# Decoder layer: causal self-attention, cross-attention and a routed sign-weight feed-forward

A Trainium2 kernel in raw Bass, and a series of changes to it. Each change is traced through the code, then its result is given.

The kernel runs a decoder layer in two phases on five hand-synchronised engine queues. The first phase walks 8 head groups by 4 token chunks: the tensor engine projects, scores, mixes and projects back, with operands split into high and low parts except for the scores, while the other engines rotate, mask, normalise and add into `resid`. The second phase walks 16 token tiles through `over_tiles`, a software pipeline in which step `i` handles tile `i` (flag `a`), `t1 = i - 1` (`b`), `t2 = i - 2` (`c`) and `t3 = i - 3` (`d`); steps 0 to 3 are peeled, steps 4 to 15 run in a `Fori` loop, and steps 16 to 18 drain the tail. The eight PSUM banks of `ps` are shared between stages and most SBUF buffers have one or two slots. In the second phase a hand-over is typically a semaphore that rises by a fixed amount per tile and is awaited at a count computed from the step index.

## The inputs

The reference program's inputs, by name, type and shape:

~~~text
x: float32 [32, 64, 512]
ctx_4096: float32 [32, 64, 512]
L0_attn_Wq: float32 [512, 4096]
L0_attn_Wk: float32 [512, 1024]
L0_attn_Wv: float32 [512, 1024]
L0_attn_Wo: float32 [4096, 512]
L0_attn_bo: float32 [512]
L0_xattn_Wq: float32 [64, 64]
L0_xattn_bq: float32 [64]
L0_xattn_Wk: float32 [64, 64]
L0_xattn_bk: float32 [64]
L0_xattn_Wv: float32 [64, 64]
L0_xattn_bv: float32 [64]
L0_xattn_Wo: float32 [64, 64]
L0_xattn_bo: float32 [64]
L0_ffn_weight: float32 [512, 512]
L0_ffn_bias: float32 [512]
L0_ffn_gate_w: float32 [8, 512]
L0_ffn_in_channel_scale: float32 [8, 512]
L0_ffn_out_channel_scale: float32 [8, 512]
~~~

## The kernel

This version passes the check below. Parts that the changes do not touch are left out, as marked.

~~~python
from contextlib import ExitStack
import concourse.bass as bass
import numpy as np
from concourse import mybir
ALU = mybir.AluOpType
ACT = mybir.ActivationFunctionType
AX_X = mybir.AxisListType.X
F32 = mybir.dt.float32
F32R = mybir.dt.float32r
P = 128
BANK = 512
B, T, C = 32, 64, 512
TOKENS = B * T
G, REP, D = 8, 4, 128
KT = C // P
CHUNK = 512
CHUNKS = TOKENS // CHUNK
PAIRS = CHUNK // P
TILES = TOKENS // P
GCOLS = (REP + 2) * D
XH, LH = 8, 64
E = 8
EPS = 1e-5
ATTN_SCALE = float(D) ** -0.5
CROSS_SCALE = float(LH) ** -0.5
MASKED = -1e38
PROJ_TILES = REP + 2
ROPE_TILES = REP + 1
COS, SIN, MASK, IDENT, CONSTS = 0, T, 2 * T, 3 * T, 3 * T + P
BANK_PROJ, BANK_SCORE, BANK_TURN, BANK_ACC = 0, 2, 4, 6
def decoder_layer(nc, x, ctx, wqkv, wo, attn_bo, consts, x_wq, x_bq, x_wk, x_bk, x_wv, x_bv,
                  x_wo, x_bo, f_w, f_bias, f_gate, f_in, f_out, out):
    outer = ExitStack()
    with outer:
        def sem(name):
            return outer.enter_context(nc.semaphore(name))
        def sb(stack, name, shape, dt=F32):
            return stack.enter_context(nc.sbuf_tensor(name, shape, dt))
        ps = outer.enter_context(nc.psum_tensor("ps", [P, 8, BANK], F32))
# ... lines 40 to 154 left out
        ALL = G * CHUNKS
        def over_groups(eng, iteration, finish):
            for c in range(CHUNKS):
                iteration(c, 0, c, c == 0, False)
            with eng.Fori(1, G - 1) as g:
                for c in range(CHUNKS):
                    iteration(g * CHUNKS + c, g, c, False, False)
            for c in range(CHUNKS):
                iteration(ALL - CHUNKS + c, G - 1, c, False, True)
            finish(ALL)
        PEEL, TAIL = 4, 3
        def over_tiles(eng, step):
            for i in range(PEEL):
                step(i, i % 2, True, i >= 1, i >= 2, i >= 3)
            with eng.Fori(0, (TILES - PEEL) // 2) as h:
                for odd in range(2):
                    step(h * 2 + (PEEL + odd), odd, True, True, True, True)
            for i in range(TILES, TILES + TAIL):
                step(i, i % 2, False, i < TILES + 1, i < TILES + 2, True)
        def score_columns(b, j):
            return (b // 2) * 4 + 2 * j + b % 2
        @block.sync
        def _(sp):
# ... lines 178 to 185 left out
            def load_wo(g):
                sp.wait_ge(w_low_done, g + 1)
                sp.dma_start(stage_wo, wo[g]).then_inc(wo_loaded, 16)
            def load_wqkv(g):
                sp.wait_ge(wo_low_done, g)
                sp.dma_start(stage[:, :, :], wqkv[g]).then_inc(wqkv_loaded, 16)
# ... lines 192 to 209 left out
            SMALL = 16 * 13
# ... lines 211 to 216 left out
            def step(i, odd, a, b, c, d):
                if a:
                    if not isinstance(i, int) or i >= 2:
                        sp.wait_ge(v_projected, i - 1)
                    sp.dma_start(ctx_t[:, odd, :], ct[i] if isinstance(i, int) else
                                 ctx[bass.ts(i, P), :]).then_inc(ctx_loaded[odd], 16)
                if d:
                    t = i - 3
                    sp.wait_ge(x3_done, t + 1)
                    sp.dma_start(ot[t] if isinstance(t, int) else out[bass.ts(t, P), :],
                                 final[:, 1 - odd, :]).then_inc(stored[1 - odd], 16)
# ... lines 228 to 231 left out
        def _(pe):
# ... lines 233 to 244 left out
            def project(j, c):
                acc = ps[:, BANK_PROJ + j % 2, :]
                cols = slice(j * D, (j + 1) * D)
                tok = slice(c * CHUNK, (c + 1) * CHUNK)
                for k in range(KT):
                    mm(acc, w_high[:, k, cols], x_high[:, k, tok], start=(k == 0), stop=False)
                    mm(acc, w_high[:, k, cols], x_low[:, k, tok], start=False, stop=False)
                    last = mm(acc, w_low[:, k, cols], x_high[:, k, tok], start=False, stop=(k == KT - 1))
                last.then_inc(projected, 1)
            def turn_probs(m):
                for h in range(2):
                    pe.wait_ge(normed, 2 * m + h + 1)
                    for q in range(2):
                        for j in range(2):
                            seg = (2 * h + q) * 4 + 2 * j
                            last = nc.tensor.transpose(
                                ps[:, BANK_TURN + h, (2 * q + j) * P:(2 * q + j + 1) * P],
                                prob[:, seg:seg + 2, :].rearrange("p a b -> p (a b)"), ident)
                    last.then_inc(pt_turned, 1)
            def mix(m, r):
                bank = (BANK_ACC, BANK_ACC + 1, BANK_TURN, BANK_TURN + 1)[r]
                pe.wait_ge(pt_low_done, 2 * m + r // 2 + 1)
                pe.wait_ge(v_low_done, m + 1)
                if r == 2:
                    pe.wait_ge(pt_low_done, 2 * m + 1)
                rhs_high = pt_high[:, r, :, :].rearrange("p a b -> p (a b)")
                rhs_low = pt_low[:, r, :, :].rearrange("p a b -> p (a b)")
                mm(ps[:, bank, :], v_high[:, r, :], rhs_high, start=True, stop=False)
                mm(ps[:, bank, :], v_high[:, r, :], rhs_low, start=False, stop=False)
                mm(ps[:, bank, :], v_low[:, r, :], rhs_high, start=False, stop=True).then_inc(mixed, 1)
            def out_project(m, r):
                pe.wait_ge(o_low_done, 4 * m + r + 1)
                if r >= 2:
                    pe.wait_ge(resid_added, 4 * m + r - 1)
                acc = ps[:, BANK_ACC + r % 2, :]
                for h in range(REP):
                    mm(acc, o_high[:, r % 2, h, :], wo_high[:, h, :], start=(h == 0), stop=False)
                    mm(acc, o_high[:, r % 2, h, :], wo_low[:, h, :], start=False, stop=False)
                    last = mm(acc, o_low[:, r % 2, h, :], wo_high[:, h, :], start=False, stop=(h == REP - 1))
                last.then_inc(out_projected, 1)
            def attention_a(m):
                if not isinstance(m, int) or m >= 1:
                    pe.wait_ge(o_low_done, 4 * m)
                turn_probs(m)
            def attention_b(m):
                if not isinstance(m, int) or m >= 1:
                    pe.wait_ge(resid_added, 4 * m)
                for r in range(PAIRS):
                    mix(m, r)
# ... lines 294 to 335 left out
            def finish(n):
                m = n - 1
                attention_a(m)
                attention_b(m)
                for r in range(PAIRS):
                    out_project(m, r)
# ... lines 342 to 344 left out
            pe.wait_ge(blocks_loaded, 16 * 8)
            pe.wait_ge(sign_step, 3 * KT)
            def step(i, odd, a, b, c, d):
                old = not isinstance(i, int)
                t1, t2, t3 = i - 1, i - 2, i - 3
                o1 = 1 - odd
                if a:
                    pe.wait_ge(ctx_loaded[odd], (i - odd) * 8 + 16 if old else (i // 2) * 16 + 16)
                    if old or i >= 4:
                        pe.wait_ge(out_scale_copied, i - 3)
                    elif i:
                        pe.wait_ge(k_copied, i)
                    for k in range(KT):
                        last = mm(ps[:, 0, k * P:(k + 1) * P], ctx_t[:, odd, k * P:(k + 1) * P],
                                  blocks[:, 1, :], start=True, stop=True)
                    last.then_inc(k_projected, 1)
                    if old or i >= 3:
                        pe.wait_ge(x2_copied, i - 2)
                    elif i:
                        pe.wait_ge(xv_copied, i)
                    mm(ps[:, 1, :], blocks[:, 2, :], ctx_t[:, odd, :], start=True, stop=True)\
                        .then_inc(v_projected, 1)
                if b:
                    pe.wait_ge(x_normed, 2 * t1 + 2)
                    if old or t1 >= 1:
                        pe.wait_ge(sum2_done, t1)
                    for h in range(XH):
                        last = nc.tensor.transpose(ps[:, 2 + h // 4, (h % 4) * P:(h % 4 + 1) * P],
                                                   xdiag[:, h, :], ident)
                        if h % 4 == 3:
                            last.then_inc(diag_turned, 1)
                if d:
                    pe.wait_ge(routed, t3 + 1)
                    nc.tensor.transpose(ps[0:E, 4, 0:P], routing[:, :], ident).then_inc(routing_turned, 1)
                if a:
                    pe.wait_ge(x1_done, i + 1)
                    if old or i >= 3:
                        pe.wait_ge(r_exp_done, i - 2)
                    for k in range(KT):
                        last = mm(ps[:, 5, k * P:(k + 1) * P], x1[:, odd, k * P:(k + 1) * P],
                                  blocks[:, 0, :], start=True, stop=True)
                    last.then_inc(q_projected, 1)
                if b:
                    pe.wait_ge(diag_copied, 2 * t1 + 2)
                    pe.wait_ge(xv_copied, t1 + 1)
                    if old or i >= 4:
                        pe.wait_ge(scaled_done, i - 3)
                    for h in range(XH):
                        l0 = (h % 4) * P + (h // 4) * LH
                        last = mm(ps[:, 6, l0:l0 + LH], xdiag_turn[:, h, :], xv[:, o1, l0:l0 + LH],
                                  start=True, stop=True)
                    last.then_inc(x_mixed, 1)
                if d:
                    pe.wait_ge(routing_copied, t3 + 1)
                    for k in range(KT):
                        last = mm(ps[:, 7, k * P:(k + 1) * P], in_cs[:, k * P:(k + 1) * P],
                                  routing_turn[:, :], start=True, stop=True)
                    last.then_inc(in_scaled, 1)
                    if a:
                        pe.wait_ge(k_copied, i + 1)
                    else:
                        pe.wait_ge(out_scale_copied, t3)
                    mm(ps[:, 0, :], routing_turn[:, :], out_cs[:, :], start=True, stop=True)\
                        .then_inc(out_scale_ready, 1)
                if c:
                    pe.wait_ge(x2_done, t2 + 1)
                    if a:
                        pe.wait_ge(xv_copied, i + 1)
                    else:
                        pe.wait_ge(x2_copied, t2)
                    for k in range(KT):
                        last = nc.tensor.transpose(ps[:, 1, k * P:(k + 1) * P],
                                                   x2[:, odd, k * P:(k + 1) * P], ident)
                    last.then_inc(x2_turned, 1)
                if b:
                    pe.wait_ge(mix_copied, t1 + 1)
                    mm(ps[:, 2, :], blocks[:, 3, :], xmix[:, :], start=True, stop=True).then_inc(cross_done, 1)
                if a:
                    pe.wait_ge(q_copied, 1)
                    pe.wait_ge(k_copied, i + 1)
                    pe.wait_ge(q_copied, i + 1)
                    if d:
                        pe.wait_ge(routing_copied, t3 + 1)
                    for hh in range(2):
                        rows = slice(hh * LH, (hh + 1) * LH)
                        for lt in range(KT):
                            for bb in range(2):
                                cols = slice(bb * T, (bb + 1) * T)
                                last = mm(ps[bb * T:(bb + 1) * T, 3 + hh, lt * LH:(lt + 1) * LH],
                                          xq_turn[rows, lt, cols], xk_turn[rows, lt, cols],
                                          start=True, stop=True)
                    last.then_inc(x_scored, 1)
                if c:
                    pe.wait_ge(x2_copied, t2 + 1)
                    if a:
                        pe.wait_ge(q_copied, i + 1)
                    else:
                        pe.wait_ge(r_exp_done, t2)
                    for k in range(KT):
                        last = mm(ps[:, 5, 0:E], x2_turn[:, odd, k, :], gate_w[:, k, :],
                                  start=(k == 0), stop=(k == KT - 1))
                    last.then_inc(logits_done, 1)
                if d:
                    pe.wait_ge(u_low_done, t3 + 1)
                    if b:
                        pe.wait_ge(mix_copied, t1 + 1)
                    else:
                        pe.wait_ge(scaled_done, t3)
                    for k in range(KT):
                        mm(ps[:, 6, :], u_high[:, k, :], sign_w[:, k, :], start=(k == 0), stop=False)
                        last = mm(ps[:, 6, :], u_low[:, k, :], sign_w[:, k, :], start=False, stop=(k == KT - 1))
                    last.then_inc(signed_done, 1)
            over_tiles(pe, step)
        @block.scalar
        def _(act):
            def copy(dst, src):
                return nc.scalar.activation(dst, src, ACT.Copy)
            for t in range(TILES):
                act.wait_ge(x_turned, t + 1)
                copy(x_high[:, :, t * P:(t + 1) * P],
                     ps[:, t % 8, :].rearrange("p (k t) -> p k t", k=KT)).then_inc(x_high_done, 1)
            def swap(n, c, j):
                slot, bank = (c + j) % 2, BANK_PROJ + j % 2
                act.wait_ge(projected, PROJ_TILES * n + j + 1)
                if not isinstance(n, int) or ROPE_TILES * n + j >= 2:
                    act.wait_ge(rotated, ROPE_TILES * n + j - 1)
                copy(swapped[0:64, slot, :], ps[64:128, bank, :])
                copy(swapped[64:128, slot, :], ps[0:64, bank, :]).then_inc(swap_done, 1)
            def exponential(m):
                for h in range(2):
                    act.wait_ge(shifted, 2 * m + h + 1)
                    half = prob[:, 8 * h:8 * h + 8, :]
                    nc.scalar.activation(half, half, ACT.Exp, scale=ATTN_SCALE).then_inc(exp_done, 1)
            def turn_high(m):
                for h in range(2):
                    act.wait_ge(pt_turned, 2 * m + h + 1)
                    if not isinstance(m, int) or m >= 1:
                        act.wait_ge(mixed, 4 * m)
                    for b in range(2):
                        rows = slice(b * T, (b + 1) * T)
                        last = copy(pt_high[rows, 2 * h:2 * h + 2, b, :],
                                    ps[rows, BANK_TURN + h, :].rearrange("p (q j) -> p q j", q=2))
                    last.then_inc(pt_high_done, 1)
            def mixed_high(m, r):
                bank = (BANK_ACC, BANK_ACC + 1, BANK_TURN, BANK_TURN + 1)[r]
                act.wait_ge(mixed, 4 * m + r + 1)
                if r >= 2 or not isinstance(m, int) or m >= 1:
                    act.wait_ge(out_projected, 4 * m + r - 1)
                src = ps[:, bank, :].rearrange("p (b h t) -> p b h t", b=2, h=REP)
                dst = o_high[:, r % 2, :, :].rearrange("p h (b t) -> p b h t", b=2)
                copy(dst, src).then_inc(o_high_done, 1)
            def iteration(n, g, c, first, last_group):
                m = n - 1
# ... lines 498 to 521 left out
            def finish(n):
                m = n - 1
                exponential(m)
                turn_high(m)
                for r in range(PAIRS):
                    mixed_high(m, r)
            over_groups(act, iteration, finish)
            act.wait_ge(small_loaded, 16 * 13)
            def step(i, odd, a, b, c, d):
                old = not isinstance(i, int)
                t1, t2, t3 = i - 1, i - 2, i - 3
                o1 = 1 - odd
                if b:
                    act.wait_ge(x_shifted, t1 + 1)
                    nc.scalar.activation(xprob[:, :, :], xprob[:, :, :], ACT.Exp, scale=CROSS_SCALE)\
                        .then_inc(x_exp_done, 1)
                if a:
                    act.wait_ge(v_projected, i + 1)
                    if old or i >= 2:
                        act.wait_ge(x_mixed, i - 1)
                    nc.scalar.activation(xv[:, odd, :], ps[:, 1, :], ACT.Identity, bias=bias_cols[:, 0:1])\
                        .then_inc(xv_copied, 1)
                if d:
                    act.wait_ge(routing_turned, t3 + 1)
                    if old or t3 >= 1:
                        act.wait_ge(out_scale_ready, t3)
                    copy(routing_turn[:, :], ps[0:E, 4, 0:P]).then_inc(routing_copied, 1)
                if b:
                    for h in range(2):
                        act.wait_ge(diag_turned, 2 * t1 + h + 1)
                        if h == 0 and (old or t1 >= 1):
                            act.wait_ge(x_mixed, t1)
                        copy(xdiag_turn[:, 4 * h:4 * h + 4, :],
# ... lines 555 to 559 left out
                if d:
                    act.wait_ge(out_scale_ready, t3 + 1)
                    if old or t3 >= 1:
                        act.wait_ge(scaled_done, t3)
                    copy(out_scale[:, :], ps[:, 0, :]).then_inc(out_scale_copied, 1)
                    act.wait_ge(u_done, t3 + 1)
                    if old or t3 >= 1:
                        act.wait_ge(signed_done, t3)
                    copy(u_high[:, :, :], u[:, :, :]).then_inc(u_high_done, 1)
                if c:
                    act.wait_ge(x2_turned, t2 + 1)
                    if old or t2 >= 2:
                        act.wait_ge(u_done, t2 - 1)
                    copy(x2_turn[:, odd, :, :], ps[:, 1, :].rearrange("p (k t) -> p k t", k=KT))\
                        .then_inc(x2_copied, 1)
                    act.wait_ge(r_max_done, t2 + 1)
                    if old or t2 >= 1:
                        act.wait_ge(routed, t2)
                    nc.scalar.activation(r_exp[:, :], ps[:, 5, 0:E], ACT.Exp, bias=r_max[:, 0:1],
                                         accum_out=r_sum[:, 0:1]).then_inc(r_exp_done, 1)
            over_tiles(act, step)
        @block.vector
        def _(dve):
            v = nc.vector
            v.memset(pt_high[:, :, :, :].bitcast(F32), 0.0)
            v.memset(pt_low[:, :, :, :].bitcast(F32), 0.0).then_inc(zeroed, 1)
            def low(dst, src, high):
                return v.tensor_tensor(dst, src, high, ALU.subtract)
            def split_w_high(g, n):
                dve.wait_ge(wqkv_loaded, 16 * g + 16)
                if n is not None:
                    dve.wait_ge(projected, PROJ_TILES * n)
                v.tensor_copy(w_high[:, :, :], stage[:, :, :]).then_inc(w_high_done, 1)
            def split_wo_high(g, n):
                dve.wait_ge(wo_loaded, 16 * g + 16)
                if n is not None:
                    dve.wait_ge(out_projected, 4 * n)
                v.tensor_copy(wo_high[:, :, :], stage_wo).then_inc(wo_high_done, 1)
# ... lines 598 to 603 left out
            def times_cos(n, c, j):
                slot, bank = (c + j) % 2, BANK_PROJ + j % 2
                dve.wait_ge(swap_done, ROPE_TILES * n + j + 1)
                if not isinstance(n, int) or ROPE_TILES * n + j >= 2:
                    dve.wait_ge(rotated, ROPE_TILES * n + j - 1)
                v.tensor_tensor(by_cos[:, slot, :].rearrange("p (b t) -> p b t", t=T),
                                ps[:, bank, :].rearrange("p (b t) -> p b t", t=T),
                                cos.unsqueeze(1).to_broadcast([P, 8, T]), ALU.mult).then_inc(cos_done, 1)
            def shift(m):
                for h in range(2):
                    dve.wait_ge(scored, 2 * m + h + 1)
                    if not isinstance(m, int) or m >= 1:
                        dve.wait_ge(pt_turned, 2 * m)
                    v.tensor_tensor(prob[:, 8 * h:8 * h + 8, :],
                                    ps[:, BANK_SCORE + h, :].rearrange("p (a s) -> p a s", s=T),
                                    causal.unsqueeze(1).to_broadcast([P, 8, T]), ALU.add).then_inc(masked, 1)
                for h in range(2):
                    seg = slice(8 * h, 8 * h + 8)
                    dve.wait_ge(masked, 2 * m + h + 1)
                    v.tensor_reduce(row_max[:, seg], prob[:, seg, :], AX_X, ALU.max).then_inc(max_done, 1)
                for h in range(2):
                    seg = slice(8 * h, 8 * h + 8)
                    dve.wait_ge(max_done, 2 * m + h + 1)
                    v.tensor_tensor(prob[:, seg, :], prob[:, seg, :],
                                    row_max[:, seg].unsqueeze(2).to_broadcast([P, 8, T]),
                                    ALU.subtract).then_inc(shifted, 1)
            def sums(m):
                for h in range(2):
                    seg = slice(8 * h, 8 * h + 8)
                    dve.wait_ge(exp_done, 2 * m + h + 1)
                    v.tensor_reduce(row_sum[:, seg], prob[:, seg, :], AX_X, ALU.add).then_inc(sum_done, 1)
                for h in range(2):
                    seg = slice(8 * h, 8 * h + 8)
                    dve.wait_ge(sum_done, 2 * m + h + 1)
                    v.reciprocal(row_inv[:, seg], row_sum[:, seg]).then_inc(inv_done, 1)
            def turn_low(m):
                for h in range(2):
                    dve.wait_ge(pt_high_done, 2 * m + h + 1)
                    for b in range(2):
                        rows = slice(b * T, (b + 1) * T)
                        last = low(pt_low[rows, 2 * h:2 * h + 2, b, :],
                                   ps[rows, BANK_TURN + h, :].rearrange("p (q j) -> p q j", q=2),
                                   pt_high[rows, 2 * h:2 * h + 2, b, :].bitcast(F32))
                    last.then_inc(pt_low_done, 1)
            def mixed_low(m, r):
                bank = (BANK_ACC, BANK_ACC + 1, BANK_TURN, BANK_TURN + 1)[r]
                dve.wait_ge(o_high_done, 4 * m + r + 1)
                perm = "p h (b t) -> p b h t"
                low(o_low[:, r % 2, :, :].rearrange(perm, b=2),
                    ps[:, bank, :].rearrange("p (b h t) -> p b h t", b=2, h=REP),
                    o_high[:, r % 2, :, :].bitcast(F32).rearrange(perm, b=2)).then_inc(o_low_done, 1)
            def add(m, c, r):
                dve.wait_ge(out_projected, 4 * m + r + 1)
                tile = resid[:, c * PAIRS + r, :]
                v.tensor_tensor(tile, ps[:, BANK_ACC + r % 2, :], tile, ALU.add).then_inc(resid_added, 1)
            def iteration(n, g, c, first, last_group):
                m, mc = n - 1, (c - 1) % CHUNKS
# ... lines 661 to 677 left out
                if first:
                    dve.wait_ge(x_turned, TILES)
                    dve.wait_ge(const_loaded, 32)
                    for t in range(TILES):
                        v.tensor_tensor(resid[:, t, :], resid[:, t, :], bo_row, ALU.add).then_inc(biased, 1)
                    dve.wait_ge(biased, TILES)
                else:
                    add(m, mc, 0)
                    mixed_low(m, 2)
                    add(m, mc, 1)
                    mixed_low(m, 3)
                    add(m, mc, 2)
                    add(m, mc, 3)
                if c == 0:
                    split_wo_high(g, None if first else n)
            def finish(n):
                m = n - 1
                shift(m)
                sums(m)
                turn_low(m)
                mixed_low(m, 0)
                mixed_low(m, 1)
                for r in range(PAIRS):
                    add(m, CHUNKS - 1, r)
                    if r < 2:
                        mixed_low(m, r + 2)
            over_groups(dve, iteration, finish)
            dve.wait_ge(projected, ALL * PROJ_TILES)
            v.memset(blocks[:, :, :], 0.0).then_inc(blocks_zeroed, 1)
            v.memset(xdiag[:, :, :], 0.0).then_inc(diag_zeroed, 1)
            v.memset(minus_half[:, :], -0.5).then_inc(diag_zeroed, 1)
            dve.wait_ge(small_loaded, 16 * 13)
            for k in range(KT):
                if k:
                    dve.wait_ge(sign_step, 3 * k)
                v.tensor_scalar(below[:, :], raw_w[:, k, :], 0.0, None, ALU.is_lt).then_inc(sign_step, 1)
                v.tensor_scalar(raw_w[:, k, :], raw_w[:, k, :], 0.0, None, ALU.is_gt).then_inc(sign_step, 1)
                dve.wait_ge(sign_step, 3 * k + 2)
                v.tensor_tensor(sign_w[:, k, :], raw_w[:, k, :], below[:, :], ALU.subtract).then_inc(sign_step, 1)
            dve.wait_ge(resid_added, 4 * ALL)
            def stats_of(k, t, src):
                v.bn_stats(stats[:, k, :], src).then_inc(norm_step[k], 1)
            def stats_landed(k, t):
                dve.wait_ge(norm_step[k], 3 * t + 1)
            def moments_of(k, t):
                v.bn_aggr(moments[:, k, :], stats[:, k, :]).then_inc(norm_step[k], 1)
                dve.wait_ge(norm_step[k], 3 * t + 2)
                v.tensor_scalar(var_eps[:, k:k + 1], moments[:, k, 1:2], EPS, None, ALU.add)\
                    .then_inc(norm_step[k], 1)
            def normalise(k, t, dst, src, done):
                dve.wait_ge(rstd_done[k], t + 1)
                v.tensor_scalar(dst, src, moments[:, k, 0:1], rstd[:, k:k + 1],
                                ALU.subtract, ALU.mult).then_inc(done, 1)
            def resid_tile(i):
                return resid[:, i, :] if isinstance(i, int) else \
                    resid[:, :, :].rearrange("p i c -> p (i c)")[:, bass.ts(i, C)]
            def step(i, odd, a, b, c, d):
                old = not isinstance(i, int)
                t1, t2, t3 = i - 1, i - 2, i - 3
                o1 = 1 - odd
                if b:
                    dve.wait_ge(x_scored, t1 + 1)
                    halves = ps[:, 3:5, 0:KT * LH].rearrange("p a (h e) -> p a h e", e=LH)
                    v.tensor_reduce(x_max[:, :].rearrange("p (a h) -> p a h", a=2), halves, AX_X, ALU.max)\
                        .then_inc(x_max_done, 1)
                if a:
                    stats_of(0, i, resid_tile(i))
                    stats_landed(0, i)
                if b:
                    dve.wait_ge(x_max_done, t1 + 1)
                    for hh in range(2):
                        seg = slice(4 * hh, 4 * hh + 4)
                        last = v.tensor_tensor(
                            xprob[:, seg, :], ps[:, 3 + hh, 0:KT * LH].rearrange("p (h e) -> p h e", e=LH),
                            x_max[:, seg].unsqueeze(2).to_broadcast([P, 4, LH]), ALU.subtract)
                    last.then_inc(x_shifted, 1)
                if a:
                    moments_of(0, i)
                    dve.wait_ge(k_projected, i + 1)
                    if old or i >= 1:
                        dve.wait_ge(x_scored, i)
                    v.tensor_tensor(xk_turn[:, :, :], ps[:, 0, :].rearrange("p (k q) -> p k q", k=KT),
                                    bias_rows[:, 1:2, :].to_broadcast([P, KT, P]), ALU.add).then_inc(k_copied, 1)
                    if old or i >= 2:
                        dve.wait_ge(sum2_done, i - 1)
                    normalise(0, i, x1[:, odd, :], resid_tile(i), x1_done)
                if b:
                    dve.wait_ge(x_exp_done, t1 + 1)
                    v.tensor_reduce(x_sum[:, :], xprob[:, :, :], AX_X, ALU.add).then_inc(x_sum_done, 1)
                    dve.wait_ge(x_sum_done, t1 + 1)
                    v.reciprocal(x_inv[:, :], x_sum[:, :]).then_inc(x_inv_done, 1)
                if a:
                    dve.wait_ge(q_projected, i + 1)
                    v.tensor_tensor(xq_turn[:, :, :], ps[:, 5, :].rearrange("p (k q) -> p k q", k=KT),
                                    bias_rows[:, 0:1, :].to_broadcast([P, KT, P]), ALU.add).then_inc(q_copied, 1)
                if d:
                    dve.wait_ge(in_scaled, t3 + 1)
                    if old or t3 >= 1:
                        dve.wait_ge(u_low_done, t3)
                    v.tensor_tensor(u[:, :, :], ps[:, 7, :].rearrange("p (k t) -> p k t", k=KT),
                                    x2_turn[:, o1, :, :], ALU.mult).then_inc(u_done, 1)
                if b:
                    dve.wait_ge(cross_done, t1 + 1)
                    v.scalar_tensor_tensor(xsum2[:, :], ps[:, 2, :], bias_cols[:, 1:2], x1[:, o1, :],
                                           ALU.add, ALU.add).then_inc(sum2_done, 1)
                    dve.wait_ge(sum2_done, t1 + 1)
                    stats_of(1, t1, xsum2[:, :])
                    stats_landed(1, t1)
                if c:
                    dve.wait_ge(logits_done, t2 + 1)
                    v.tensor_reduce(r_max[:, :], ps[:, 5, 0:E], AX_X, ALU.max, negate=True).then_inc(r_max_done, 1)
                if b:
                    moments_of(1, t1)
                if d:
                    dve.wait_ge(signed_done, t3 + 1)
                    dve.wait_ge(out_scale_copied, t3 + 1)
                    v.tensor_tensor(xsum3[:, :], ps[:, 6, :], out_scale[:, :], ALU.mult).then_inc(scaled_done, 1)
                if b:
                    if old or t1 >= 2:
                        dve.wait_ge(x2_turned, t1 - 1)
                        dve.wait_ge(x2_biased_done, t1 - 1)
                    normalise(1, t1, x2[:, o1, :], xsum2[:, :], x2_done)
                if d:
                    dve.wait_ge(scaled_done, t3 + 1)
                    dve.wait_ge(x2_biased_done, t3 + 1)
                    v.tensor_tensor(xsum3[:, :], xsum3[:, :], x2_biased[:, o1, :], ALU.add).then_inc(sum3_done, 1)
                    dve.wait_ge(sum3_done, t3 + 1)
                    stats_of(2, t3, xsum3[:, :])
                if c:
                    dve.wait_ge(r_exp_done, t2 + 1)
                    v.reciprocal(r_inv[:, :], r_sum[:, :]).then_inc(r_inv_done, 1)
                    if d:
                        stats_landed(2, t3)
                    dve.wait_ge(r_inv_done, t2 + 1)
                    if old or t2 >= 1:
                        dve.wait_ge(routing_turned, t2)
                    v.tensor_scalar(routing[:, :], r_exp[:, :], r_inv[:, 0:1], None, ALU.mult).then_inc(routed, 1)
                elif d:
                    stats_landed(2, t3)
                if d:
                    moments_of(2, t3)
                    if old or t3 >= 2:
                        dve.wait_ge(stored[o1], (i - odd) * 8 - 16 - 16 * (1 - odd) if old
                                    else 16 * (t3 // 2))
                    normalise(2, t3, final[:, o1, :], xsum3[:, :], x3_done)
            over_tiles(dve, step)
        @block.gpsimd
        def _(pool):
            gp = nc.gpsimd
            def split_w_low(g):
                pool.wait_ge(w_high_done, g + 1)
                gp.tensor_tensor(w_low[:, :, :], stage[:, :, :], w_high[:, :, :].bitcast(F32),
                                 ALU.subtract).then_inc(w_low_done, 1)
            def split_wo_low(g):
                pool.wait_ge(wo_high_done, g + 1)
                gp.tensor_tensor(wo_low[:, :, :], stage_wo, wo_high[:, :, :].bitcast(F32),
                                 ALU.subtract).then_inc(wo_low_done, 1)
            def rotate(n, c, j, first):
                slot = (c + j) % 2
                pool.wait_ge(swap_done, ROPE_TILES * n + j + 1)
                part = swapped[:, slot, :].rearrange("p (b t) -> p b t", t=T)
                gp.tensor_tensor(part, part, sin.unsqueeze(1).to_broadcast([P, 8, T]), ALU.mult)\
                    .then_inc(sin_done, 1)
                pool.wait_ge(sin_done, ROPE_TILES * n + j + 1)
                pool.wait_ge(cos_done, ROPE_TILES * n + j + 1)
                if j == 0 and not first:
                    pool.wait_ge(scored, 2 * n)
                dst = k_rot[:, :].rearrange("p (b t) -> p b t", t=T) if j == 0 else \
                    q_rot[:, (j - 1) // 2, :, (j - 1) % 2, :]
                gp.tensor_tensor(dst, by_cos[:, slot, :].rearrange("p (b t) -> p b t", t=T), part,
                                 ALU.add).then_inc(rotated, 1)
            def normalise(m):
                for h in range(2):
                    seg = slice(8 * h, 8 * h + 8)
                    pool.wait_ge(inv_done, 2 * m + h + 1)
                    gp.tensor_tensor(prob[:, seg, :], prob[:, seg, :],
                                     row_inv[:, seg].unsqueeze(2).to_broadcast([P, 8, T]),
                                     ALU.mult).then_inc(normed, 1)
            split_w_low(0)
            def iteration(n, g, c, first, last_group):
                rotate(n, c, 0, first)
                if not first:
                    normalise(n - 1)
                for j in range(1, ROPE_TILES):
                    rotate(n, c, j, first)
                if c == CHUNKS - 1 and not last_group:
                    split_w_low(g + 1)
                if c == 0:
                    split_wo_low(g)
            def finish(n):
                normalise(n - 1)
            over_groups(pool, iteration, finish)
            pool.wait_ge(diag_zeroed, 2)
            pool.wait_ge(small_loaded, 16 * 13)
            def power(k, t):
                pool.wait_ge(norm_step[k], 3 * t + 3)
                gp.tensor_tensor(rstd[:, k:k + 1], var_eps[:, k:k + 1], minus_half[:, :], ALU.pow)\
                    .then_inc(rstd_done[k], 1)
            def step(i, odd, a, b, c, d):
                old = not isinstance(i, int)
                t1, t2, t3 = i - 1, i - 2, i - 3
                o1 = 1 - odd
                if a:
                    if old or i >= 1:
                        pool.wait_ge(x1_done, i)
                    power(0, i)
                if b:
                    pool.wait_ge(x_inv_done, t1 + 1)
                    if old or t1 >= 1:
                        pool.wait_ge(diag_turned, 2 * t1)
                    for bb in range(2):
                        rows = slice(bb * T, (bb + 1) * T)
                        gp.tensor_tensor(xdiag[rows, :, bb * T:(bb + 1) * T], xprob[rows, :, :],
                                         x_inv[rows, :].unsqueeze(2).to_broadcast([T, XH, LH]), ALU.mult)\
                            .then_inc(x_normed, 1)
                        pool.wait_ge(x_normed, 2 * t1 + bb + 1)
                if c:
                    pool.wait_ge(x2_done, t2 + 1)
                    if old or t2 >= 2:
                        pool.wait_ge(sum3_done, t2 - 1)
                    gp.tensor_tensor(x2_biased[:, odd, :], x2[:, odd, :], fbias_row[:, :], ALU.add)\
                        .then_inc(x2_biased_done, 1)
                if d:
                    pool.wait_ge(u_high_done, t3 + 1)
                    if old or t3 >= 1:
                        pool.wait_ge(signed_done, t3)
                    gp.tensor_tensor(u_low[:, :, :], u[:, :, :], u_high[:, :, :].bitcast(F32),
                                     ALU.subtract).then_inc(u_low_done, 1)
                if b:
                    power(1, t1)
                if d:
                    power(2, t3)
            over_tiles(pool, step)
def _shape_constants():
    freqs = (1.0 / np.float32(10000.0) ** (np.arange(0, D, 2, dtype=np.float32) / D)).astype(np.float32)
    angle = np.arange(T, dtype=np.float32)[None, :] * freqs[:, None]
    cos, sin = np.cos(angle).astype(np.float32), np.sin(angle).astype(np.float32)
    table = np.zeros((P, CONSTS), np.float32)
    table[:, COS:COS + T] = np.concatenate([cos, cos])
    table[:, SIN:SIN + T] = np.concatenate([-sin, sin])
    late = np.arange(T)[None, :] > (np.arange(P) % T)[:, None]
    table[:, MASK:MASK + T] = np.where(late, np.float32(MASKED), np.float32(0))
    table[:, IDENT:IDENT + P] = np.eye(P, dtype=np.float32)
    return table
def _halves(w, heads):
    return w.reshape(C, heads, D // 2, 2).transpose(0, 1, 3, 2).reshape(C, heads, D)
def kernel(**inputs):
# ... lines 925 to 943 left out
    args = [nc.dram_tensor(k, v.shape, mybir.dt.from_np(v.dtype), kind="ExternalInput").ap()
            for k, v in arrays.items()]
    args.append(nc.dram_tensor("out", (TOKENS, C), F32, kind="ExternalOutput").ap())
# ... lines 947 to 950 left out
~~~

## The check

Each version is built for the chip and then run in the instruction-level simulator with its race detector on. The run must end, and the outputs must be finite and agree with the reference within bounds. A version can fail by a data race (a PSUM bank conflict among them), a semaphore race, a deadlock, NaN or inf, wrong values, a read of memory that it has not written, or a refusal by the build. The simulator fills memory that was never written with NaN and refuses most reads of bytes that still belong to an earlier tile.

## Change 1, to the kernel above

~~~diff
--- before.py
+++ after.py
@@ -438,8 +438,6 @@
                     pe.wait_ge(x2_copied, t2 + 1)
                     if a:
                         pe.wait_ge(q_copied, i + 1)
-                    else:
-                        pe.wait_ge(r_exp_done, t2)
                     for k in range(KT):
                         last = mm(ps[:, 5, 0:E], x2_turn[:, odd, k, :], gate_w[:, k, :],
                                   start=(k == 0), stop=(k == KT - 1))
@@ -448,8 +446,6 @@
                     pe.wait_ge(u_low_done, t3 + 1)
                     if b:
                         pe.wait_ge(mix_copied, t1 + 1)
-                    else:
-                        pe.wait_ge(scaled_done, t3)
                     for k in range(KT):
                         mm(ps[:, 6, :], u_high[:, k, :], sign_w[:, k, :], start=(k == 0), stop=False)
                         last = mm(ps[:, 6, :], u_low[:, k, :], sign_w[:, k, :], start=False, stop=(k == KT - 1))
~~~

The change removes the two tail waits of the tensor engine on `r_exp_done` and `scaled_done`, which stood before the gate matmuls and the `sign_w` matmuls. Two things are to be checked: whether the previous tile's `r_exp` activation has read `ps[:, 5, 0:E]` before the tail gate matmuls write it, and whether the previous `xsum3` multiply has read `ps[:, 6, :]` before the tail `sign_w` matmuls write it.

The tail gate matmuls run at `i` = 16 and 17 for `t2` = 14 and 15, and the tile before `t2` is `t3`. Earlier in the same step `d` is true and the tensor engine passes `pe.wait_ge(routed, t3 + 1)`, a count of 14 or 15. The vector engine raises `routed` for that tile only after its own `dve.wait_ge(r_exp_done, t2 + 1)` one step before, which under that step's index is also 14 or 15. This is the threshold that the removed line asked for, so the activation has read `ps[:, 5, 0:E]`.

The removed `scaled_done` wait applied where `b` is false: `i` = 17 and 18, with `t3` = 14 and 15. There `pe.wait_ge(u_low_done, t3 + 1)` remains. GpSimd computes that `u_low` after `pool.wait_ge(u_high_done, t3 + 1)`, and ScalarE issues that `u_high` copy only after passing `act.wait_ge(scaled_done, t3)`. The multiply of tile `t3 - 1`, which raises `scaled_done` to `t3`, has therefore read `ps[:, 6, :]` before the `sign_w` matmuls overwrite it.

Verdict: it passes the check.

Result: the version passed the check.

## Change 2, to the kernel above

~~~diff
--- before.py
+++ after.py
@@ -715,15 +715,14 @@
                 dve.wait_ge(sign_step, 3 * k + 2)
                 v.tensor_tensor(sign_w[:, k, :], raw_w[:, k, :], below[:, :], ALU.subtract).then_inc(sign_step, 1)
             dve.wait_ge(resid_added, 4 * ALL)
-            def stats_of(k, t, src):
-                v.bn_stats(stats[:, k, :], src).then_inc(norm_step[k], 1)
-            def stats_landed(k, t):
-                dve.wait_ge(norm_step[k], 3 * t + 1)
-            def moments_of(k, t):
-                v.bn_aggr(moments[:, k, :], stats[:, k, :]).then_inc(norm_step[k], 1)
-                dve.wait_ge(norm_step[k], 3 * t + 2)
-                v.tensor_scalar(var_eps[:, k:k + 1], moments[:, k, 1:2], EPS, None, ALU.add)\
-                    .then_inc(norm_step[k], 1)
+            def moments_of(k, t, src):
+                s = norm_step[k]
+                v.bn_stats(stats[:, k, :], src).then_inc(s, 1)
+                dve.wait_ge(s, 1)
+                dve.wait_ge(s, 3 * t + 1)
+                v.bn_aggr(moments[:, k, :], stats[:, k, :]).then_inc(s, 1)
+                dve.wait_ge(s, 3 * t + 2)
+                v.tensor_scalar(var_eps[:, k:k + 1], moments[:, k, 1:2], EPS, None, ALU.add).then_inc(s, 1)
             def normalise(k, t, dst, src, done):
                 dve.wait_ge(rstd_done[k], t + 1)
                 v.tensor_scalar(dst, src, moments[:, k, 0:1], rstd[:, k:k + 1],
@@ -741,8 +740,7 @@
                     v.tensor_reduce(x_max[:, :].rearrange("p (a h) -> p a h", a=2), halves, AX_X, ALU.max)\
                         .then_inc(x_max_done, 1)
                 if a:
-                    stats_of(0, i, resid_tile(i))
-                    stats_landed(0, i)
+                    moments_of(0, i, resid_tile(i))
                 if b:
                     dve.wait_ge(x_max_done, t1 + 1)
                     for hh in range(2):
@@ -752,21 +750,20 @@
                             x_max[:, seg].unsqueeze(2).to_broadcast([P, 4, LH]), ALU.subtract)
                     last.then_inc(x_shifted, 1)
                 if a:
-                    moments_of(0, i)
+                    if old or i >= 2:
+                        dve.wait_ge(sum2_done, i - 1)
+                    normalise(0, i, x1[:, odd, :], resid_tile(i), x1_done)
+                if b:
+                    dve.wait_ge(x_exp_done, t1 + 1)
+                    v.tensor_reduce(x_sum[:, :], xprob[:, :, :], AX_X, ALU.add).then_inc(x_sum_done, 1)
+                    dve.wait_ge(x_sum_done, t1 + 1)
+                    v.reciprocal(x_inv[:, :], x_sum[:, :]).then_inc(x_inv_done, 1)
+                if a:
                     dve.wait_ge(k_projected, i + 1)
                     if old or i >= 1:
                         dve.wait_ge(x_scored, i)
                     v.tensor_tensor(xk_turn[:, :, :], ps[:, 0, :].rearrange("p (k q) -> p k q", k=KT),
                                     bias_rows[:, 1:2, :].to_broadcast([P, KT, P]), ALU.add).then_inc(k_copied, 1)
-                    if old or i >= 2:
-                        dve.wait_ge(sum2_done, i - 1)
-                    normalise(0, i, x1[:, odd, :], resid_tile(i), x1_done)
-                if b:
-                    dve.wait_ge(x_exp_done, t1 + 1)
-                    v.tensor_reduce(x_sum[:, :], xprob[:, :, :], AX_X, ALU.add).then_inc(x_sum_done, 1)
-                    dve.wait_ge(x_sum_done, t1 + 1)
-                    v.reciprocal(x_inv[:, :], x_sum[:, :]).then_inc(x_inv_done, 1)
-                if a:
                     dve.wait_ge(q_projected, i + 1)
                     v.tensor_tensor(xq_turn[:, :, :], ps[:, 5, :].rearrange("p (k q) -> p k q", k=KT),
                                     bias_rows[:, 0:1, :].to_broadcast([P, KT, P]), ALU.add).then_inc(q_copied, 1)
@@ -781,41 +778,31 @@
                     v.scalar_tensor_tensor(xsum2[:, :], ps[:, 2, :], bias_cols[:, 1:2], x1[:, o1, :],
                                            ALU.add, ALU.add).then_inc(sum2_done, 1)
                     dve.wait_ge(sum2_done, t1 + 1)
-                    stats_of(1, t1, xsum2[:, :])
-                    stats_landed(1, t1)
+                    moments_of(1, t1, xsum2[:, :])
                 if c:
                     dve.wait_ge(logits_done, t2 + 1)
                     v.tensor_reduce(r_max[:, :], ps[:, 5, 0:E], AX_X, ALU.max, negate=True).then_inc(r_max_done, 1)
                 if b:
-                    moments_of(1, t1)
+                    if old or t1 >= 2:
+                        dve.wait_ge(x2_turned, t1 - 1)
+                        dve.wait_ge(x2_biased_done, t1 - 1)
+                    normalise(1, t1, x2[:, o1, :], xsum2[:, :], x2_done)
+                if c:
+                    dve.wait_ge(r_exp_done, t2 + 1)
+                    v.reciprocal(r_inv[:, :], r_sum[:, :]).then_inc(r_inv_done, 1)
+                    dve.wait_ge(r_inv_done, t2 + 1)
+                    if old or t2 >= 1:
+                        dve.wait_ge(routing_turned, t2)
+                    v.tensor_scalar(routing[:, :], r_exp[:, :], r_inv[:, 0:1], None, ALU.mult).then_inc(routed, 1)
                 if d:
                     dve.wait_ge(signed_done, t3 + 1)
                     dve.wait_ge(out_scale_copied, t3 + 1)
                     v.tensor_tensor(xsum3[:, :], ps[:, 6, :], out_scale[:, :], ALU.mult).then_inc(scaled_done, 1)
-                if b:
-                    if old or t1 >= 2:
-                        dve.wait_ge(x2_turned, t1 - 1)
-                        dve.wait_ge(x2_biased_done, t1 - 1)
-                    normalise(1, t1, x2[:, o1, :], xsum2[:, :], x2_done)
-                if d:
                     dve.wait_ge(scaled_done, t3 + 1)
                     dve.wait_ge(x2_biased_done, t3 + 1)
                     v.tensor_tensor(xsum3[:, :], xsum3[:, :], x2_biased[:, o1, :], ALU.add).then_inc(sum3_done, 1)
                     dve.wait_ge(sum3_done, t3 + 1)
-                    stats_of(2, t3, xsum3[:, :])
-                if c:
-                    dve.wait_ge(r_exp_done, t2 + 1)
-                    v.reciprocal(r_inv[:, :], r_sum[:, :]).then_inc(r_inv_done, 1)
-                    if d:
-                        stats_landed(2, t3)
-                    dve.wait_ge(r_inv_done, t2 + 1)
-                    if old or t2 >= 1:
-                        dve.wait_ge(routing_turned, t2)
-                    v.tensor_scalar(routing[:, :], r_exp[:, :], r_inv[:, 0:1], None, ALU.mult).then_inc(routed, 1)
-                elif d:
-                    stats_landed(2, t3)
-                if d:
-                    moments_of(2, t3)
+                    moments_of(2, t3, xsum3[:, :])
                     if old or t3 >= 2:
                         dve.wait_ge(stored[o1], (i - odd) * 8 - 16 - 16 * (1 - odd) if old
                                     else 16 * (t3 // 2))
~~~

The change merges `stats_of`, `stats_landed` and `moments_of` into one function with an added wait for 1, and reorders the vector engine's work in `step`. Two things are to be checked: whether the new vector order leaves no cycle among the engines' waits in any step, and whether `bn_aggr` reads `stats[:, k, :]` only after tile `t`'s `bn_stats` has landed.

Several vector increments now come later, among them `x_shifted` after `moments_of(0, ...)`, `k_copied` of tile `i` after `normalise(0, ...)` and the `x_sum` work, `r_max_done` after `bn_aggr`, and `scaled_done` of `t3` after `routed`. `rstd_done[0]` comes from the first block of GpSimd's step, fed by `norm_step[0]` just above, and `x_exp_done` from the first block of ScalarE's step, fed by `x_shifted`; both precede `k_copied` without needing it. The query matmuls then find `x1_done` and `x_inv_done` already issued. Towards `rstd_done[1]` and `r_exp_done`, the waits `act.wait_ge(scaled_done, t3)` and `pe.wait_ge(scaled_done, i - 3)` ask for tile `t3 - 1`, multiplied one step earlier, while `u_done` and `r_max_done` stand ahead in the new order. `moments_of` waits only on the vector engine's own increments. No circle closes.

Each tile adds three to `norm_step[k]`: `bn_stats`, `bn_aggr` and the `EPS` add. Before tile `t`, `3 * t` have been issued, so `dve.wait_ge(s, 3 * t + 1)` passes only when this tile's `bn_stats` has landed. The wait for 1 never asks for more than that count.

Verdict: it passes the check.

Result: the version passed the check.

## Change 3, on top of change 2

~~~diff
--- before.py
+++ after.py
@@ -352,8 +352,6 @@
                     pe.wait_ge(ctx_loaded[odd], (i - odd) * 8 + 16 if old else (i // 2) * 16 + 16)
                     if old or i >= 4:
                         pe.wait_ge(out_scale_copied, i - 3)
-                    elif i:
-                        pe.wait_ge(k_copied, i)
                     for k in range(KT):
                         last = mm(ps[:, 0, k * P:(k + 1) * P], ctx_t[:, odd, k * P:(k + 1) * P],
                                   blocks[:, 1, :], start=True, stop=True)
~~~

The change removes the wait on `k_copied` that the tensor engine makes in steps 1 to 3 before the key matmuls into `ps[:, 0, :]`. Two things are to be checked: whether the vector engine has read the previous tile's keys from `ps[:, 0, :]` before those matmuls overwrite them, and whether the `out_scale_copied` wait begins at the first step that follows an `out_cs` matmul into that bank.

In steps 1 to 3 the key matmuls overwrite `ps[:, 0, :]`, which the vector engine reads for tile `i - 1` in the `xk_turn` add, raising `k_copied` to `i`. In the step before, `a` was true, and ahead of its scoring matmuls the tensor engine passed `pe.wait_ge(k_copied, i + 1)` under that step's index: 1 in step 0, 2 in step 1, 3 in step 2. Those waits precede the key matmuls on the same queue and ask for the same counts as the removed line, so the previous keys have been read.

The `out_cs` matmul writes the bank under `d`, which is first true at `i` = 3, where `t3` is 0. In that step it stands after the key matmuls and behind `pe.wait_ge(k_copied, i + 1)`, a count of 4. The first key matmuls to follow it belong to step 4, in the loop, where `old` is true and `pe.wait_ge(out_scale_copied, i - 3)` asks for 1, tile 0's copy. Each later loop step asks for one more, matching one `out_cs` matmul per step.

Verdict: it passes the check.

Result: the version passed the check.

## Change 4, on top of change 2

~~~diff
--- before.py
+++ after.py
@@ -365,7 +365,7 @@
                     mm(ps[:, 1, :], blocks[:, 2, :], ctx_t[:, odd, :], start=True, stop=True)\
                         .then_inc(v_projected, 1)
                 if b:
-                    pe.wait_ge(x_normed, 2 * t1 + 2)
+                    pe.wait_ge(x_normed, t1 + 1)
                     if old or t1 >= 1:
                         pe.wait_ge(sum2_done, t1)
                     for h in range(XH):
~~~

The change lowers the count of `x_normed` for which the tensor engine waits before transposing `xdiag`, from `2 * t1 + 2` to `t1 + 1`. Two things are to be checked: whether the wait on `diag_turned` keeps GpSimd from rewriting `xdiag` before the previous transposes have read it, and whether `x_normed` reaching `t1 + 1` means that both halves of `xdiag` are written for tile `t1`.

The eight transposes of a tile raise `diag_turned` twice, at `h` = 3 and `h` = 7. From tile 1 on, GpSimd passes `pool.wait_ge(diag_turned, 2 * t1)` before it writes `xdiag`. Matmuls complete in program order, so that count means all transposes of earlier tiles have finished. Between tiles the buffer is guarded.

GpSimd raises `x_normed` twice per tile: for rows 0 to 63 at `bb` = 0, then for rows 64 to 127 at `bb` = 1. In step 1, with `t1` = 0, the tensor engine now waits for `t1 + 1`, which is 1, and the first half alone supplies it. GpSimd's own `pool.wait_ge(x_normed, 2 * t1 + bb + 1)` also asks for 1 there.

The same increment thus releases two instructions: the transpose of `xdiag[:, 0, :]`, which reads all 128 partitions, and the write of rows 64 to 127. The `diag_turned` wait is skipped at `t1` = 0, so nothing orders them. GpSimd can write `xdiag` while the transposes read it: a data race, in which a read that comes first takes the memset's zeros.

Verdict: it fails with a data race.

Result: the version failed with a data race.

~~~text
RaceCondition: Single-core race (core 0)
WRITE(xdiag) without proper synchronization with prior op READ(xdiag) which is PE instruction #5215, but this WRITE is only synchronized with PE instructions through #5209.
Prior Instruction I-2703 :  PE Matmult wait:S[x_normed]>=1 out=[dt.float32@ps_set+1024:[[4096, 128], [1, 128]]] in=[dt.float32@const_set+192:[[320, 128], [1, 128]], dt.float32@xdiag_set:[[1024, 128], [1, 128]]] start_tensor_calc=True stop_tensor_calc=True is_transpose=True tile_size=(128, 128) tile_position=(0, 0) 
Current Instruction I-6099 :  PL TensorTensor wait:S[x_normed]>=1 out=[dt.float32@xdiag_set+65600:[[1024, 64], [128, 8], [1, 64]]] in=[dt.float32@xprob_set+32768:[[512, 64], [1, 512]], dt.float32@x_inv_set+512:[[8, 64], [1, 8], [0, 64]]] op=AluOpType.mult  update:S[x_normed]++1
~~~

## Change 5, on top of change 3

~~~diff
--- before.py
+++ after.py
@@ -358,8 +358,6 @@
                     last.then_inc(k_projected, 1)
                     if old or i >= 3:
                         pe.wait_ge(x2_copied, i - 2)
-                    elif i:
-                        pe.wait_ge(xv_copied, i)
                     mm(ps[:, 1, :], blocks[:, 2, :], ctx_t[:, odd, :], start=True, stop=True)\
                         .then_inc(v_projected, 1)
                 if b:
~~~

The change removes the wait on `xv_copied` that the tensor engine makes in steps 1 and 2 before the value matmul into `ps[:, 1, :]`. Two things are to be checked: whether ScalarE has read the previous tile's values from `ps[:, 1, :]` before that matmul overwrites them, and whether from step 3 the `x2_copied` wait covers every earlier reader of that bank.

In step 0 the value matmul fills `ps[:, 1, :]` and raises `v_projected` to 1. ScalarE waits for that, reads the whole bank into `xv` and raises `xv_copied` to 1. After that matmul the tensor engine's waits in step 0 are on `x1_done`, `k_copied` and `q_copied`, all raised by the vector engine from statistics, keys and queries. Step 1 waits for `ctx_loaded[odd]`, issues its key matmuls and then, with the `elif i` branch gone, the value matmul into the same bank. `pe.wait_ge(xv_copied, t1 + 1)` stands further down that step, behind the matmul. Nothing orders tile 1's write after ScalarE's read of tile 0. The PSUM page of the Trainium skill states that two engines in one bank and quadrant at once collide and that the hardware does not arbitrate.

From step 3, the step before has waited for `xv_copied` ahead of its `x2` transposes, which leaves the `x2_turn` copy of tile `i - 3` as the last reader; `pe.wait_ge(x2_copied, i - 2)` counts that copy. The bank conflict lies in step 1.

Verdict: it fails with a data race.

Result: the version failed with a data race.

~~~text
PsumBankConflict: PSUM bank conflict (core 0): PE WRITE(ps) and the earlier Activation READ(ps) both use PSUM bank 1, partitions 0-31, and nothing orders them: the earlier instruction is Activation instruction #721 and engine PE is only synchronized with Activation instructions through #720. Two engines may not access one 2048-byte PSUM bank within the same 32-partition quadrant at the same time, reads included and whether or not their bytes overlap (here partitions 0-127 on Activation and 0-127 on PE): the bank is one single-ported RAM per partition and the hardware does not arbitrate. On trn2 the NEFF runs to completion and NRT reports TRAINIUM_NC_ERROR_TYPE_PSUM_COLLISION (NRT_EXEC_COMPLETED_WITH_ERR, code 1004), a colliding read can return corrupted data and a colliding Activation or DVE write is mostly dropped; measured for every pairing of a PE write, an Activation read or write and a DVE read or write in one block, clean across quadrants and across banks. Order the two with a semaphore wait, or put them on different banks. (neuron-cc's scheduler fences such pairs, in a pass concourse does not run; Tile serializes the accesses to each PSUM bank.)
[cut]
~~~

## Change 6, on top of change 2

~~~diff
--- before.py
+++ after.py
@@ -402,16 +402,12 @@
                     last.then_inc(in_scaled, 1)
                     if a:
                         pe.wait_ge(k_copied, i + 1)
-                    else:
-                        pe.wait_ge(out_scale_copied, t3)
                     mm(ps[:, 0, :], routing_turn[:, :], out_cs[:, :], start=True, stop=True)\
                         .then_inc(out_scale_ready, 1)
                 if c:
                     pe.wait_ge(x2_done, t2 + 1)
                     if a:
                         pe.wait_ge(xv_copied, i + 1)
-                    else:
-                        pe.wait_ge(x2_copied, t2)
                     for k in range(KT):
                         last = nc.tensor.transpose(ps[:, 1, k * P:(k + 1) * P],
                                                    x2[:, odd, k * P:(k + 1) * P], ident)
@@ -420,7 +416,6 @@
                     pe.wait_ge(mix_copied, t1 + 1)
                     mm(ps[:, 2, :], blocks[:, 3, :], xmix[:, :], start=True, stop=True).then_inc(cross_done, 1)
                 if a:
-                    pe.wait_ge(q_copied, 1)
                     pe.wait_ge(k_copied, i + 1)
                     pe.wait_ge(q_copied, i + 1)
                     if d:
@@ -438,8 +433,6 @@
                     pe.wait_ge(x2_copied, t2 + 1)
                     if a:
                         pe.wait_ge(q_copied, i + 1)
-                    else:
-                        pe.wait_ge(r_exp_done, t2)
                     for k in range(KT):
                         last = mm(ps[:, 5, 0:E], x2_turn[:, odd, k, :], gate_w[:, k, :],
                                   start=(k == 0), stop=(k == KT - 1))
~~~

The change removes the tail waits on `out_scale_copied`, `x2_copied` and `r_exp_done`, and the wait for `q_copied` to reach 1. Two things are to be checked: whether ScalarE has copied the previous tile's `ps[:, 0, :]` before the tail `out_cs` matmul overwrites it, and whether the previous tile's `r_exp` activation has read `ps[:, 5, 0:E]` before the tail gate matmuls write it.

The tail `out_cs` matmuls belong to `t3` = 13, 14 and 15 and overwrite `ps[:, 0, :]`, which ScalarE read for tile `t3 - 1` in `copy(out_scale[:, :], ps[:, 0, :])` one step earlier. Ahead of them the tensor engine passes `pe.wait_ge(routing_copied, t3 + 1)`. ScalarE raises that count with the `routing_turn` copy of the current step, and its queue is strict FIFO: the `out_scale` copy and the `u_high`, `x2_turn` and `r_exp` instructions of the preceding step all stand ahead of it. The bank has been read.

The tail gate matmuls have `t2` = 14 and 15. In the same step `pe.wait_ge(routed, t3 + 1)` asks for 14 or 15, and the vector engine raised that count only after waiting for `r_exp_done` at the same number, so `ps[:, 5, 0:E]` has been read.

The removed `x2_copied` threshold, `t2`, was awaited one step earlier before the gate matmuls. The wait for `q_copied` at 1 is contained in `pe.wait_ge(q_copied, i + 1)`, since `i` is at least 0.

Verdict: it passes the check.

Result: the version passed the check.
